# A change to a kernel

A Trainium2 kernel in Tile for eight cores. Each change is traced through the code before it is run; then its result is given, and at the end why.

## The inputs

From the reference program:

~~~python
kernel_name = 'mk_sandwich_d1_jaxref_r8_02f88b'
~~~

The reference program's inputs, by name, type and shape, before any split over the cores:

~~~text
L0_attn_x: bfloat16 [8, 512, 128]
L0_attn_W_in: bfloat16 [128, 128]
L0_attn_W_router: bfloat16 [4, 128]
L0_attn_W_kv: bfloat16 [256, 128]
L0_attn_W_beta: bfloat16 [128, 128]
L0_attn_b_beta: bfloat16 [4, 32]
L0_attn_W_q: bfloat16 [32, 128]
L0_attn_W_out: bfloat16 [128, 32]
L0_ffn_w1_w: bfloat16 [512, 128]
L0_ffn_w1_s: bfloat16 [512]
L0_ffn_w2_w: bfloat16 [512, 128]
L0_ffn_w2_s: bfloat16 [512]
L0_ffn_h1_w: bfloat16 [512, 512]
L0_ffn_h1_s: bfloat16 [512]
L0_ffn_h2_w: bfloat16 [512, 512]
L0_ffn_h2_s: bfloat16 [512]
L0_ffn_w3_w: bfloat16 [128, 512]
L0_ffn_w3_s: bfloat16 [128]
~~~

## The kernel

This version passes the check below.

~~~python
import numpy as np
import concourse.bass as bass
from concourse import mybir
from contextlib import ExitStack
dt = mybir.dt
A = mybir.AluOpType
F = mybir.ActivationFunctionType
AX = mybir.AxisListType.X
T = 512
NB = 4
NS = 32
WS = [96, 96, 96, 104, 120]
WO = [0, 96, 192, 288, 392]
NW = len(WS)
WM = max(WS)
G = 4
PC = 24
HD = 12
f32, f16, bf16 = dt.float32, dt.float16, dt.bfloat16
def input_shard_spec():
    return {"L0_attn_x": (("core_a", "core_b", "hbm"), None, None)}
def kernel(tc, ins, outs):
    nc = tc.nc
    x_in = ins["L0_attn_x"]
    g = lambda k: ins[k][:]
    V, S, PE, GP, SP = nc.vector, nc.scalar, nc.tensor, nc.gpsimd, nc.sync
    with ExitStack() as es:
        cst = es.enter_context(tc.sbuf_pool(name="cst", bufs=1))
        big = es.enter_context(tc.sbuf_pool(name="big", bufs=1))
        dram = es.enter_context(tc.tile_pool(name="dram", bufs=1, space=bass.MemoryType.DRAM))
        sps = es.enter_context(tc.psum_pool(name="sps", bufs=1))
        mps = es.enter_context(tc.psum_pool(name="mps", bufs=2))
        hps = es.enter_context(tc.psum_pool(name="hps", bufs=1))
        rps = [sps.tile([128, 512], f32, name=f"ps{k}")[:, 0:NS] for k in range(1)]
        def bank(dtype=f32, name="bank"):
            return mps.tile([128, 2048 // (4 if dtype == f32 else 2)], dtype, name=name, bufs=3 if name == "bank" else 2)
        def pbank(dtype=f32):
            return bank(dtype, "pbank")
        xs = big.tile([128, 4, 128], bf16, name="xs")
        xsrc = x_in[0].rearrange("(c p) d -> p c d", p=128)
        SP.dma_start(out=xs[:, 0], in_=xsrc[:, 0])
        misc = np.zeros((128, 128 + 120 + 122 + 1 + 16), np.float32)
        misc[:, 0:128] = np.eye(128)
        misc[:120, 128:248] = np.arange(120)[:, None] <= np.arange(120)[None, :]
        misc[:, 248:370] = np.arange(122)[None, :]
        misc[:, 370] = np.arange(128)
        misc[:, 371:387] = (np.arange(4)[None, :] < np.arange(4)[:, None]).reshape(1, 16)
        miscd = nc.inline_tensor(np.ascontiguousarray(misc))
        miscf = cst.tile([128, 387], f32, name="miscf")
        SP.dma_start(out=miscf[:, 0:128], in_=miscd[:, 0:128])
        GP.dma_start(out=miscf[:, 128:387], in_=miscd[:, 128:387])
        ident = miscf[:, 0:128]
        iotap = miscf[:, 370:371]
        trimask = miscf[:, 371:387]
        m16 = cst.tile([128, 370], f16, name="m16")
        ident16 = m16[:, 0:128]
        tri16 = m16[:, 128:248]
        iota0 = m16[:, 248:370]
        identb = cst.tile([128, 128], bf16, name="identb")
        V.tensor_copy(identb[:], ident)
        Mt = [big.tile([128, WM // 2, 2, 128], f16, name=f"M{h}") for h in range(2)]
        hist = big.tile([128, WM + 1, NS], f16, name="hist")
        histT = big.tile([128, 128, NS], f16, name="histT")
        Slast = big.tile([128, NS], f16, name="Slast")
        xres = big.tile([WM, NW, 128], bf16, name="xres")
        woT = big.tile([128, 128], f32, name="woT")
        w1s = big.tile([128, 1, 512], bf16, name="w1s")
        w2s = big.tile([128, 1, 512], bf16, name="w2s")
        h1s = big.tile([128, 4, 512], bf16, name="h1s")
        h2s = big.tile([128, 4, 512], bf16, name="h2s")
        w3s = big.tile([128, 4, 128], bf16, name="w3s")
        s3b = big.tile([128, 128], bf16, name="s3b")
        wkvT = big.tile([128, NB, 64], bf16, name="wkvT")
        wbT = big.tile([128, 128], bf16, name="wbT")
        bb = big.tile([128, 128], bf16, name="bb")
        qtok = big.tile([WM, NW, NS], f32, name="qtok")
        smh = big.tile([WM, NW, NB], f32, name="smh")
        act = big.tile([WM, NW, NB], f16, name="act")
        uw16 = big.tile([WM, NW, NB], f16, name="uw16")
        xtok = big.tile([WM, NW, 128], f16, name="xtok")
        mine = big.tile([WM, NW, 128], bf16, name="mine")
        halfm = big.tile([128, 4], f32, name="halfm")
        neghalf = big.tile([128, 4], f32, name="neghalf")
        V.memset(halfm[:], 0.5)
        V.memset(neghalf[:], -0.5)
        warm = big.tile([128, 1], f32, name="warm")
        GP.tensor_tensor(warm[:], halfm[:, 0:1], halfm[:, 0:1], op=A.pow)
        scrA = [dram.tile([NB, W, 2, NS], f16, name=f"scrA{w}") for w, W in enumerate(WS)]
        scrB = [dram.tile([NB, W, 2, NS], f16, name=f"scrB{w}") for w, W in enumerate(WS)]
        hd = [dram.tile([128, 128, NS], f16, name=f"hd{k}") for k in range(2)]
        sv = {}
        def rsqrt(pool, var, P, n, nm, eps=1e-5):
            v = pool.tile([128, n], f32, name=nm + "v")
            r = pool.tile([128, n], f32, name=nm + "r")
            V.tensor_scalar(v[0:P], var, eps, None, op0=A.add)
            sv["pow"] = GP.tensor_tensor(r[0:P], v[0:P], neghalf[0:P, 0:n], op=A.pow)
            return r
        wk = es.enter_context(tc.sbuf_pool(name="wk", bufs=2))
        wk1 = es.enter_context(tc.sbuf_pool(name="wk1", bufs=1))
        rot = {
            nm: [wk1.tile([128, NS], f16, name=f"{nm}{k}") for k in range(4)] for nm in ("U", "dZ", "th", "ct")
        }
        pst = es.enter_context(tc.sbuf_pool(name="pst", bufs=1))
        es2 = es.enter_context(ExitStack())
        stp = es2.enter_context(tc.sbuf_pool(name="stp", bufs=2))
        pes = es.enter_context(ExitStack())
        pro = pes.enter_context(tc.sbuf_pool(name="pro", bufs=1))
        wnat = pro.tile([128, 5, 128], bf16, name="wnat")
        S.dma_start(out=wnat[:, 0], in_=g("L0_attn_W_in")[:, :])
        SP.dma_start(out=wnat[0:32, 4], in_=g("L0_attn_W_q")[:, :])
        SP.dma_start(out=wnat[32:36, 4], in_=g("L0_attn_W_router")[:, :])
        S.dma_start(out=wnat[:, 1:3], in_=g("L0_attn_W_kv").rearrange("(a p) d -> p a d", p=128))
        S.dma_start(out=wnat[:, 3], in_=g("L0_attn_W_beta")[:, :])
        SP.dma_start(out=xs[:, 1:4], in_=xsrc[:, 1:4])
        S.dma_start(out=bb[:], in_=g("L0_attn_b_beta").rearrange("n i -> (n i)").partition_broadcast(128))
        wout = pro.tile([128, 32], bf16, name="wout")
        SP.dma_start(out=wout[:], in_=g("L0_attn_W_out")[:, :])
        st = pro.tile([128, 4, 6], f32, name="st")
        mv = pro.tile([128, 4, 2], f32, name="mv")
        xh = pro.tile([128, 4, 128], f32, name="xh")
        xhT = pro.tile([128, 512], f32, name="xhT")
        th0 = xh[:].rearrange("p c d -> p (c d)")
        xp = pro.tile([128, 560], f32, name="xp")
        winT = pro.tile([128, 128], f32, name="winT")
        wrq = pro.tile([128, 36], f32, name="wrq")
        lg = pro.tile([WM, NW, 4], f32, name="lg")
        mx = pro.tile([WM, NW], f32, name="mx")
        sm = pro.tile([WM, NW, 4], f32, name="sm")
        sms = pro.tile([WM, NW], f32, name="sms")
        cmp = pro.tile([WM, NW, 4, 4], f32, name="cmp")
        eq = pro.tile([WM, NW, 4, 4], f32, name="eq")
        rk = pro.tile([WM, NW, 4], f32, name="rk")
        uw = pro.tile([WM, NW, 4], f32, name="uw")
        def project(c0, c1, nm):
            for c in range(c0, c1):
                V.bn_stats(st[:, c], xs[:, c])
                V.bn_aggr(mv[:, c], st[:, c])
            rstd = rsqrt(pro, mv[:, c0:c1, 1], 128, c1 - c0, nm)
            pxt = bank()
            for c in range(c0, c1):
                V.tensor_scalar(
                    xh[:, c], xs[:, c], mv[:, c, 0:1], rstd[:, c - c0 : c - c0 + 1], op0=A.subtract, op1=A.mult
                )
                PE.transpose(pxt[:, c * 128 : (c + 1) * 128], xh[:, c], ident)
            r = slice(c0 * 128, c1 * 128)
            S.copy(xhT[:, r], pxt[:, r])
            pxp = bank()
            PE.matmul(pxp[:, r], winT[:], xhT[:, r], start=True, stop=True)
            S.activation(th0[:, r], pxp[:, r], F.Tanh, scale=0.5)
            V.scalar_tensor_tensor(xp[:, r], th0[:, r], 1.0, pxp[:, r], op0=A.add, op1=A.mult)
        def route(w0, w1):
            n_ = w1 - w0
            ws = slice(w0, w1)
            plq = bank()
            for w in range(w0, w1):
                PE.matmul(
                    plq[0:WM, w * 36 : w * 36 + 36], xp[:, WO[w] : WO[w] + WM], wrq[:], start=True, stop=True
                )
            lq = plq[0:WM, w0 * 36 : w1 * 36].rearrange("p (w c) -> p w c", c=36)
            V.tensor_copy(lg[:, ws], lq[:, :, 32:36])
            S.copy(qtok[:, ws], lq[:, :, 0:32])
            B4 = [WM, n_, 4]
            V.tensor_reduce(mx[:, ws], lg[:, ws], axis=AX, op=A.max)
            V.tensor_tensor(sm[:, ws], lg[:, ws], mx[:, ws].unsqueeze(2).to_broadcast(B4), op=A.subtract)
            S.activation(sm[:, ws], sm[:, ws], F.Exp)
            lgm = lg[:, ws].unsqueeze(2).to_broadcast([WM, n_, 4, 4])
            lgn = lg[:, ws].unsqueeze(3).to_broadcast([WM, n_, 4, 4])
            V.tensor_tensor(cmp[:, ws], lgm, lgn, op=A.is_gt)
            V.tensor_tensor(eq[:, ws], lgm, lgn, op=A.is_equal)
            eqf = eq[:, ws].rearrange("p c n m -> p c (n m)")
            V.tensor_tensor(eqf, eqf, trimask[0:WM].unsqueeze(1).to_broadcast([WM, n_, 16]), op=A.mult)
            V.tensor_tensor(cmp[:, ws], cmp[:, ws], eq[:, ws], op=A.add)
            V.tensor_reduce(rk[:, ws], cmp[:, ws], axis=AX, op=A.add)
            V.tensor_scalar(act[:, ws], rk[:, ws], 1.5, None, op0=A.is_lt)
            V.tensor_reduce(sms[:, ws], sm[:, ws], axis=AX, op=A.add)
            V.reciprocal(sms[:, ws], sms[:, ws])
            V.tensor_tensor(sm[:, ws], sm[:, ws], sms[:, ws].unsqueeze(2).to_broadcast(B4), op=A.mult)
            V.tensor_tensor(uw[:, ws], sm[:, ws], act[:, ws], op=A.mult)
            V.tensor_reduce(sms[:, ws], uw[:, ws], axis=AX, op=A.add)
            V.tensor_scalar(sms[:, ws], sms[:, ws], 1e-8, None, op0=A.add)
            V.reciprocal(sms[:, ws], sms[:, ws])
            V.tensor_tensor(uw16[:, ws], uw[:, ws], sms[:, ws].unsqueeze(2).to_broadcast(B4), op=A.mult)
            V.tensor_scalar(smh[:, ws], sm[:, ws], 0.5, None, op0=A.mult)
        def tokens(w):
            pxk = bank()
            PE.transpose(pxk[0:WM, 0:128], xp[:, WO[w] : WO[w] + WM], ident)
            S.copy(xtok[:, w], pxk[0:WM, 0:128])
        pwt = bank(bf16)
        PE.transpose(pwt[:, 0:128], wnat[:, 0], identb[:])
        PE.transpose(pwt[:, 128:164], wnat[0:36, 4], identb[0:36, 0:36])
        V.tensor_copy(winT[:], pwt[:, 0:128])
        V.tensor_scalar(wrq[:], pwt[:, 128:164], 0.5, None, op0=A.mult)
        V.tensor_copy(m16[:], miscf[:, 0:370])
        project(0, 1, "rx0")
        with tc.issue_after(sv["pow"].ins):
            for a in range(0, WM // 2, 12):
                GP.memset(Mt[0][:, a : a + 12].rearrange("p a b c -> p (a b c)").bitcast(f32), 0.0)
        tokens(0)
        route(0, 1)
        pwu = pbank(bf16)
        for a in range(3):
            PE.transpose(pwu[:, a * 128 : (a + 1) * 128], wnat[:, 1 + a], identb[:])
        V.tensor_scalar(wkvT[:].rearrange("p n k -> p (n k)"), pwu[:, 0:256], 0.5, None, op0=A.mult)
        V.tensor_scalar(wbT[:], pwu[:, 256:384], 0.5, None, op0=A.mult)
        def rest():
            V.memset(xp[:, 512:560], 0.0)
            project(1, 4, "rx1")
            for w in range(1, NW):
                tokens(w)
            route(1, NW)
            S.activation(warm[0:WM], sm[:, NW - 1, 0:1], F.Gelu)
            wo4 = pro.tile([128, 4, 32], bf16, name="wo4")
            V.tensor_copy(wo4[:], wout[:].unsqueeze(1).to_broadcast([128, 4, 32]))
            pwo = bank(bf16)
            PE.transpose(pwo[:, 0:128], wo4[:].rearrange("p a b -> p (a b)"), identb[:])
            V.tensor_copy(woT[:], pwo[:, 0:128])
        V.memset(Slast[:], 0.0)
        win = {}
        def prep(w):
            W = WS[w]
            WG = W + 1
            d = {}
            win[w] = d
            pcb = pbank()
            pc = pcb[:, 480:484]
            PE.matmul(pc[0:W], tri16[0:W, 0:W], act[0:W, w], start=True, stop=True)
            for n in range(4):
                PE.matmul(
                    pcb[:, n * W : (n + 1) * W],
                    act[0:W, w, n : n + 1].to_broadcast([W, 128]),
                    tri16[0:W, 0:W],
                    start=True,
                    stop=True,
                )
            yield
            posA = wk.tile([WM, 4], f32, name="posA")
            V.tensor_tensor(posA[0:W], pc[0:W], act[0:W, w], op=A.mult)
            pcv = pcb[:, 0 : 4 * W].rearrange("p (n t) -> p n t", n=4)
            cm = wk.tile([1, 1], f32, name="cm")
            ci = wk.tile([1, 1], dt.int32, name="ci")
            V.tensor_reduce(cm[:], pcv[0:1, :, W - 1], axis=AX, op=A.max)
            Gm = wk1.tile([WM, 4, WM + 2], f16, name="Gm")
            yield
            d["ci"] = ci
            V.tensor_copy(ci[:], cm[:])
            pos = wk.tile([128, 4 * WM], f16, name="pos", bufs=1)
            S.copy(pos[:, 0 : 4 * W], pcb[:, 0 : 4 * W])
            for n in range(4):
                V.tensor_scalar(
                    Gm[0:W, n, 0:WG], iota0[0:W, 0:WG], posA[0:W, n : n + 1], None, op0=A.is_equal
                )
                yield
            px = pbank()
            for n in range(4):
                PE.matmul(px[:, n * W : n * W + W], xtok[0:W, w], Gm[0:W, n, 1:WG], start=True, stop=True)
            pw = px[:, 480:488].rearrange("p (z n) -> p z n", z=2)
            for n in range(4):
                for z in range(2):
                    PE.matmul(
                        pw[0:W, z, n : n + 1],
                        Gm[0:W, n, 1 - z : 1 - z + W],
                        uw16[0:W, w, n : n + 1],
                        start=True,
                        stop=True,
                    )
            yield
            xc = wk1.tile([128, 4 * WM], f16, name="xc")
            S.copy(xc[:, 0 : 2 * W], px[:, 0 : 2 * W])
            oh = wk.tile([128, 4, WM], f16, name="oh", bufs=3)
            d["oh"] = oh
            yield
            S.copy(xc[:, 2 * W : 4 * W], px[:, 2 * W : 4 * W])
            wc = wk.tile([WM, 2, 4], f32, name="wc")
            V.tensor_copy(wc[0:W], pw[0:W])
            yield
            xcn = lambda n: xc[:, n * W : n * W + W]
            pk = pbank()
            for n in range(4):
                PE.matmul(pk[0:W, n * 64 : n * 64 + 64], xcn(n), wkvT[:, n], start=True, stop=True)
            for n in range(4):
                PE.matmul(
                    pk[0:W, 256 + n * 32 : 288 + n * 32],
                    xcn(n),
                    wbT[:, n * 32 : n * 32 + 32],
                    start=True,
                    stop=True,
                )
            wb = wk1.tile([WM, 2, 4, 32], f32, name="wb")
            V.tensor_copy(
                wb[0:W].rearrange("p z n i -> p (z n) i"),
                wc[0:W].rearrange("p z n -> p (z n)").unsqueeze(2).to_broadcast([W, 8, 32]),
            )
            yield
            kv = pk[0:W, 0:256].rearrange("p (n k j) -> p n k j", n=4, k=2)
            ksq = wk1.tile([WM, 4, 32], f32, name="ksq")
            S.activation(ksq[0:W], kv[:, :, 0], F.Square)
            yield
            ss = wk.tile([WM, 4], f32, name="ss")
            V.tensor_reduce(ss[0:W], ksq[0:W], axis=AX, op=A.add)
            nrm = wk.tile([WM, 4], f32, name="nrm")
            GP.tensor_tensor(nrm[0:W], ss[0:W], halfm[0:W], op=A.pow)
            yield
            zb = wk1.tile([WM, 128], f32, name="zb")
            V.tensor_tensor(zb[0:W], pk[0:W, 256:384], bb[0:W], op=A.add)
            yield
            tA = wk1.tile([WM, 4, 2, 32], f16, name="tA")
            tB = wk1.tile([WM, 4, 2, 32], f16, name="tB")
            S.activation(zb[0:W], zb[0:W], F.Tanh, scale=0.5)
            yield
            z4 = zb[0:W].rearrange("p (n i) -> p n i", n=4)
            V.tensor_scalar(zb[0:W], zb[0:W], 0.5, 0.5, op0=A.mult, op1=A.add)
            S.mul(tB[0:W, :, 0], kv[:, :, 1], -1.0)
            yield
            V.tensor_tensor(tA[0:W, :, 0], z4, wb[0:W, 1], op=A.mult)
            yield
            V.tensor_tensor(tA[0:W, :, 1], z4, tA[0:W, :, 0], op=A.subtract)
            SP.dma_start(
                out=scrA[w][:].rearrange("n p q i -> p n (q i)"), in_=tA[0:W].rearrange("p n q i -> p n (q i)")
            )
            yield
            V.tensor_scalar(nrm[0:W], nrm[0:W], 1e-6, None, op0=A.add)
            yield
            V.reciprocal(nrm[0:W], nrm[0:W])
            yield
            kn = wk.tile([WM, 4, 32], f16, name="kn")
            sv["kn"] = V.tensor_tensor(
                kn[0:W], kv[:, :, 0], nrm[0:W].unsqueeze(2).to_broadcast([W, 4, 32]), op=A.mult
            )
            yield
            (V.tensor_copy if w == 0 else S.copy)(tB[0:W, :, 1], kn[0:W])
            SP.dma_start(
                out=scrB[w][:].rearrange("n p q i -> p n (q i)"), in_=tB[0:W].rearrange("p n q i -> p n (q i)")
            )
            ptk = pbank(f16)
            PE.transpose(ptk[:, 0:W], kn[0:W].rearrange("p n i -> p (n i)"), ident16[0:W, 0:W])
            ptw = pbank()
            PE.transpose(ptw[:, 0:W], wb[0:W, 0].rearrange("p n i -> p (n i)"), ident[0:W, 0:W])
            yield
            kncol = wk.tile([128, WM], f16, name="kncol")
            wkcol = wk.tile([128, WM], f16, name="wkcol")
            okcol = wk.tile([128, WM], f16, name="okcol")
            wcol = wk.tile([128, WM], f32, name="wcol")
            omw = wk.tile([128, WM], f32, name="omw")
            S.mul(kncol[:, 0:W], ptk[:, 0:W], -1.0)
            S.copy(wcol[:, 0:W], ptw[:, 0:W])
            yield
            V.memset(wkcol[:, 0:1], 0.0)
            V.tensor_tensor(wkcol[:, 1:W], kncol[:, 1:W], wcol[:, 0 : W - 1], op=A.mult)
            GP.tensor_tensor(okcol[:, 0:W], kncol[:, 0:W], wkcol[:, 0:W], op=A.subtract)
            GP.tensor_scalar(omw[:, 0:W], wcol[:, 0:W], -1.0, 1.0, op0=A.mult, op1=A.add)
            d.update(kncol=kncol, wkcol=wkcol, okcol=okcol, wcol=wcol, omw=omw)
            d["bcb"] = wk.tile([128, WM, 2, NS], f16, name="bcb")
            d["KV"] = wk.tile([128, WM, NS], f16, name="KV")
            d["mc"] = {}
            d["ready"] = True
            yield
            for n in range(4):
                V.tensor_scalar(oh[:, n, 0:W], pos[:, n * W : n * W + W], iotap, None, op0=A.is_equal)
                yield
        def fetchb(w, a, b):
            SP.dma_start(
                out=win[w]["bcb"][:, a:b].rearrange("p t q i -> p (t q i)"),
                in_=scrA[w][:, a:b].rearrange("n t q i -> n (t q i)").unsqueeze(1).to_broadcast([4, 32, (b - a) * 64]),
            )
        def fetch(w, a, b):
            d = win[w]
            H = WS[w] // 2
            half = int(a >= H)
            if ("stg", half) not in d:
                d["stg", half] = stp.tile([128, WM // 2, 2, NS], f16, name="stg")
            SP.dma_start(
                out=d["stg", half][:, a - half * H : b - half * H].rearrange("p t q i -> p (t q i)"),
                in_=scrB[w][:, a:b].rearrange("n t q i -> n (t q i)").unsqueeze(1).to_broadcast([4, 32, (b - a) * 64]),
            )
        def build(w, a, b):
            d = win[w]
            L = b - a
            H = WS[w] // 2
            half = int(a >= H)
            stg = d["stg", half][:, a - half * H : b - half * H]
            mc = stp.tile([128, PC, 2, NS], f16, name="mc")
            d["mc"][a] = mc
            h = (L + 1) // 2
            for lo, hi in ((0, h), (h, L)):
                cb = lambda c: c[:, a + lo : a + hi].unsqueeze(2).to_broadcast([128, hi - lo, NS])
                GP.tensor_tensor(d["KV"][:, a + lo : a + hi], stg[:, lo:hi, 0], cb(d["kncol"]), op=A.mult)
                yield
                GP.tensor_tensor(mc[:, lo:hi, 1], stg[:, lo:hi, 1], cb(d["wkcol"]), op=A.mult)
                yield from idle(2)
                GP.tensor_tensor(mc[:, lo:hi, 0], stg[:, lo:hi, 1], cb(d["okcol"]), op=A.mult)
                yield from idle(2)
        def build0(b):
            d = win[0]
            stg = d["stg", 0]
            V.tensor_tensor(
                d["KV"][:, 0:b], stg[:, 0:b, 0], d["kncol"][:, 0:b].unsqueeze(2).to_broadcast([128, b, NS]), op=A.mult
            )
            for E, z, c in ((V, 0, "okcol"), (GP, 1, "wkcol")):
                for n in range(4):
                    sl = slice(32 * n, 32 * n + 32)
                    E.tensor_tensor(
                        Mt[0][sl, 0:b, z, sl],
                        stg[sl, 0:b, 1],
                        d[c][sl, 0:b].unsqueeze(2).to_broadcast([32, b, NS]),
                        op=A.mult,
                    )
        def idle(n):
            for _ in range(n):
                yield
        def spread(w, a, b):
            H = WS[w] // 2
            h = 0 if a < H else 1
            mc = win[w]["mc"][a]
            for n in range(4):
                sl = slice(32 * n, 32 * n + 32)
                SP.dma_start(out=Mt[h][sl, a - h * H : b - h * H, :, sl], in_=mc[sl, 0 : b - a])
        def pieces(w, half):
            W = WS[w]
            lo, hi = (0, W // 2) if half == 0 else (W // 2, W)
            return [(a, min(a + PC, hi)) for a in range(lo, hi, PC)]
        def step(w, s, last):
            d = win[w]
            W = WS[w]
            H = W // 2
            M = Mt[0][:, s] if s < H else Mt[1][:, s - H]
            bcb = d["bcb"]
            prev = sv["S1"]
            pt = rps[0]
            U, dZ, th, ct = (rot[nm][s % 4][:] for nm in ("U", "dZ", "th", "ct"))
            PE.matmul(pt, ident16, d["KV"][:, s], start=True, stop=False)
            if s == 0:
                dZ0 = rot["dZ"][3][:]
                V.tensor_tensor(dZ0, prev, bcb[:, 0, 1], op=A.mult)
                PE.matmul(pt, M[:, 0], prev, start=False, stop=False)
                PE.matmul(pt, ident16, dZ0, start=False, stop=True)
            else:
                PE.matmul(pt, M[:, 0], sv["S2"], start=False, stop=False)
                PE.matmul(pt, ident16, sv["dZ"], start=False, stop=False)
                PE.matmul(pt, M[:, 1], sv["th"], start=False, stop=False)
                PE.matmul(pt, ident16, sv["ct"], start=False, stop=True)
            if s < W - 1:
                V.tensor_tensor(dZ, prev, bcb[:, s + 1, 1], op=A.mult)
            S.activation(th, pt, F.Tanh)
            S.activation(U, prev, F.Copy, scale=d["omw"][:, s : s + 1])
            if s < W - 1:
                V.tensor_tensor(ct, th, bcb[:, s + 1, 0], op=A.mult)
            if s == 0:
                S.copy(hist[:, 0], prev)
            dst = hist[:, s + 1]
            V.scalar_tensor_tensor(dst, th, d["wcol"][:, s : s + 1], U, op0=A.mult, op1=A.add)
            if last:
                V.scalar_tensor_tensor(Slast[:], th, d["wcol"][:, s : s + 1], U, op0=A.mult, op1=A.add)
            sv.update(S2=prev, S1=dst, th=th, dZ=dZ, ct=ct)
        def flush(w, a, b):
            SP.dma_start(out=hd[w % 2][a:b].rearrange("q p i -> p q i"), in_=hist[:, a:b])
        def stats(src, P):
            st_ = wk.tile([128, 6], f32, name="lnst")
            mv_ = wk.tile([128, 2], f32, name="lnmv")
            V.bn_stats(st_[0:P], src)
            yield
            V.bn_aggr(mv_[0:P], st_[0:P])
            yield
            return mv_[0:P, 0:1], rsqrt(wk, mv_[0:P, 1:2], P, 1, "ln")[0:P]
        def layernorm(src, dst, P):
            mean, r_ = yield from stats(src, P)
            yield from idle(2)
            V.tensor_scalar(dst, src, mean, r_, op0=A.subtract, op1=A.mult)
        def layernorm_add(src, dst, P, add):
            mean, r_ = yield from stats(src, P)
            yc = wk1.tile([WM, 128], f32, name="yc")
            V.tensor_scalar(yc[0:P], src, mean, None, op0=A.subtract)
            yield from idle(2)
            V.scalar_tensor_tensor(dst, yc[0:P], r_, add, op0=A.mult, op1=A.add)
        def hload(w, a, b):
            SP.dma_start(out=histT[a:b], in_=hd[w % 2][a:b])
        def prods(P):
            return [pst.tile([128, NS // 2, NB, NS], f16, name=f"prod{k}")[0:P] for k in range(2)]
        def readout(w, sq):
            W = WS[w]
            oh = win[w]["oh"]
            prod = prods(WM)
            hf = histT[0 : W + 1].rearrange("p (n j) i -> p n j i", n=4)
            def gather(ph, j0, half):
                for n in (0, 1) if half == 0 else (2, 3):
                    PE.matmul(
                        ph[0:W, :, n], oh[0 : W + 1, n, 0:W], hf[:, n, j0 : j0 + 4], start=True, stop=True
                    )
            def newph():
                return hps.tile([128, 4, NB, NS], f32, name="ph", bufs=2)
            def accum(q):
                PE.matmul(
                    sq[0:W],
                    ident16[0:W, 0:W],
                    prod[(q % 8) // 4][0:W, q // 8 * 4 + q % 4].rearrange("p n i -> p (n i)"),
                    start=(q == 0),
                    stop=(q == 31),
                )
            pa = newph()
            gather(pa, 0, 0)
            gather(pa, 0, 1)
            yield
            for j0 in range(0, 32, 8):
                pb = newph()
                for q in range(6):
                    if q < 2:
                        gather(pb, j0 + 4, q)
                    elif q > 3 and j0 < 24:
                        if q == 4:
                            pa = newph()
                        gather(pa, j0 + 8, q - 4)
                    if 0 < q < 5:
                        accum(j0 + q - 1)
                    if q > 2:
                        accum(j0 + q + 1)
                    if q == 0 and j0:
                        accum(j0 - 1)
                    if q < 4:
                        j = j0 + q
                        V.tensor_scalar(
                            prod[0][0:W, j0 // 2 + q], pa[0:W, q], qtok[0:W, w, j : j + 1], None, op0=A.mult
                        )
                    if q > 1:
                        j = j0 + 2 + q
                        S.activation(
                            prod[1][0:W, j0 // 2 + q - 2], pb[0:W, q - 2], F.Copy, scale=qtok[0:W, w, j : j + 1]
                        )
                    yield
            accum(31)
            yield
        def readout_last(w, sq):
            W = WS[w]
            oh = win[w]["oh"]
            prod = prods(WM)
            hi = histT[0 : W + 1].rearrange("p x i -> p (x i)").rearrange("p (i x) -> p i x", i=NS)
            for a in range(4):
                pt = (pbank if a < 2 else bank)(f16)
                for b in range(8):
                    PE.transpose(pt[0 : W + 1, b * 128 : b * 128 + 128], hist[:, 0 : W + 1, a * 8 + b], ident16)
                (S.copy if a % 2 else V.tensor_copy)(
                    hi[:, a * 8 : a * 8 + 8].rearrange("p i x -> p (i x)"), pt[0 : W + 1]
                )
            hf = hi.rearrange("p i (n j) -> p n j i", n=4)
            for q in range(8):
                ph = hps.tile([128, 4, NB, NS], f32, name="ph", bufs=2) if q % 2 else pbank().rearrange(
                    "p (j n i) -> p j n i", j=4, n=NB
                )
                for n in range(4):
                    PE.matmul(
                        ph[0:W, :, n], oh[0 : W + 1, n, 0:W], hf[:, n, q * 4 : q * 4 + 4], start=True, stop=True
                    )
                pr = prod[q // 4][0:W, q % 4 * 4 : q % 4 * 4 + 4]
                qs = qtok[0:W, w, q * 4 : q * 4 + 4]
                if q in (1, 4, 6):
                    for j in range(4):
                        S.activation(pr[:, j], ph[0:W, j], F.Copy, scale=qs[:, j : j + 1])
                else:
                    V.tensor_tensor(
                        pr.rearrange("p j n i -> p j (n i)"),
                        ph[0:W].rearrange("p j n i -> p j (n i)"),
                        qs.unsqueeze(2).to_broadcast([W, 4, 128]),
                        op=A.mult,
                    )
                for j in range(4):
                    PE.matmul(
                        sq[0:W],
                        ident16[0:W, 0:W],
                        pr[:, j].rearrange("p n i -> p (n i)"),
                        start=(q == 0 and j == 0),
                        stop=(q == 7 and j == 3),
                    )
            yield
        def post(w):
            W = WS[w]
            sq = bank()[:, 0:128]
            yield from (readout if w + 1 < NW else readout_last)(w, sq)
            sg = wk1.tile([WM, 128], f32, name="sg")
            s2 = wk1.tile([WM, 128], f32, name="s2")
            S.activation(s2[0:W], sq[0:W], F.Square)
            s2v = s2[0:W].rearrange("p (n i) -> p n i", n=4)
            yield
            V.tensor_tensor(s2v, s2v, smh[0:W, w].unsqueeze(2).to_broadcast([W, 4, 32]), op=A.mult)
            S.activation(sg[0:W], sq[0:W], F.Tanh, scale=0.5)
            yield
            V.scalar_tensor_tensor(sg[0:W], sg[0:W], 1.0, s2[0:W], op0=A.add, op1=A.mult)
            yield
            po = bank()
            PE.transpose(po[:, 0:W], sg[0:W], ident[0:W, 0:W])
            oT = wk1.tile([128, WM], f32, name="oT")
            S.copy(oT[:, 0:W], po[:, 0:W])
            yield
            py = bank()
            PE.matmul(py[0:W, 0:128], oT[:, 0:W], woT[:], start=True, stop=True)
            yield
            x1 = wk.tile([WM, 128], f32, name="x1")
            yield from layernorm_add(py[0:W, 0:128], x1[0:W], W, xres[0:W, w])
            yield
            xh2 = wk.tile([WM, 128], f16, name="xh2")
            yield from layernorm(x1[0:W], xh2[0:W], W)
            yield
            pz = bank(f16)
            PE.transpose(pz[:, 0:W], xh2[0:W], ident16[0:W, 0:W])
            z = wk.tile([128, WM], f16, name="z")
            S.copy(z[:, 0:W], pz[:, 0:W])
            yield
            p1, p2 = bank(), bank()
            sl_ = wk1.tile([128, 4 * WM], f32, name="sl_")
            ha = wk.tile([128, 4 * WM], f16, name="ha")
            rr = [slice(m * W, (m + 1) * W) for m in range(4)]
            hh = [slice(0, 2 * W), slice(2 * W, 4 * W)]
            for m in range(4):
                PE.matmul(p1[:, rr[m]], w1s[:, 0, m * 128 : (m + 1) * 128], z[:, 0:W], start=True, stop=True)
            yield
            for m in range(4):
                PE.matmul(p2[:, rr[m]], w2s[:, 0, m * 128 : (m + 1) * 128], z[:, 0:W], start=True, stop=True)
            S.activation(sl_[:, hh[0]], p1[:, hh[0]], F.Tanh, scale=0.5)
            yield
            S.activation(sl_[:, hh[1]], p1[:, hh[1]], F.Tanh, scale=0.5)
            yield
            for r in hh:
                V.scalar_tensor_tensor(sl_[:, r], sl_[:, r], 1.0, p1[:, r], op0=A.add, op1=A.mult)
                yield
            for r in hh:
                V.tensor_tensor(ha[:, r], sl_[:, r], p2[:, r], op=A.mult)
                yield
            for wt in (h1s, h2s):
                hb = wk.tile([128, 4 * WM], f16, name="hb")
                pab = (bank(), bank())
                def mm(m, kk):
                    PE.matmul(
                        pab[m // 2][:, rr[m % 2]],
                        wt[:, kk, m * 128 : (m + 1) * 128],
                        ha[:, rr[kk]],
                        start=(kk == 0),
                        stop=(kk == 3),
                    )
                for m in range(4):
                    for kk in range(4):
                        mm(m, kk)
                    if m == 2:
                        S.activation(hb[:, hh[0]], pab[0][:, hh[0]], F.Gelu)
                    yield
                S.activation(hb[:, hh[1]], pab[1][:, hh[0]], F.Gelu)
                yield
                ha = hb
            pf = bank()
            for kk in range(4):
                PE.matmul(
                    pf[0:W, 0:128], ha[:, kk * W : (kk + 1) * W], w3s[:, kk], start=(kk == 0), stop=(kk == 3)
                )
            yield
            yield from layernorm_add(pf[0:W, 0:128], mine[0:W, w], W, x1[0:W])
        def ffn_weights():
            for nm, t_ in (("w1", w1s), ("w2", w2s), ("h1", h1s), ("h2", h2s), ("w3", w3s)):
                SP.dma_start_transpose(out=t_[:], in_=g(f"L0_ffn_{nm}_w")[:, :])
        def scales_load():
            sc = prods(128)[0].rearrange("p a b c -> p (a b c)").bitcast(bf16).rearrange("p (k o) -> p k o", k=4)
            for k, nm in enumerate(("w1", "w2", "h1", "h2")):
                SP.dma_start(out=sc[:, k], in_=g(f"L0_ffn_{nm}_s").partition_broadcast(128))
            SP.dma_start(out=s3b[:], in_=g("L0_ffn_w3_s").partition_broadcast(128))
            return sc
        def ffn_scales_gp():
            GP.tensor_scalar(sc[:, 1], sc[:, 1], 0.5, None, op0=A.mult)
            yield
            for k, t_ in enumerate((w1s, w2s)):
                for hf in range(2):
                    r = slice(hf * 256, hf * 256 + 256)
                    GP.tensor_tensor(t_[:, 0, r], t_[:, 0, r], sc[:, k, r], op=A.mult)
                    yield
            for q in range(4):
                GP.tensor_tensor(w3s[:, q], w3s[:, q], s3b[:], op=A.mult)
                yield
        def ffn_scales():
            for k, t_ in ((2, h1s), (3, h2s)):
                for kk in range(4):
                    for q in range(4):
                        r = slice(q * 128, q * 128 + 128)
                        V.tensor_tensor(t_[:, kk, r], t_[:, kk, r], sc[:, k, r], op=A.mult)
                        yield
        ffn_weights()
        sc = scales_load()
        posts = []
        V.memset(mine[:].rearrange("p w d -> p (w d)"), 0.0)
        def run(*gens):
            for g_ in gens:
                for _ in g_:
                    pass
        def loads(w):
            for p in pieces(w, 1):
                yield from build(w, *p)
                spread(w, *p)
            if w == 0:
                posts.append(ffn_scales())
                yield from ffn_scales_gp()
            while w + 1 < NW and not win.get(w + 1, {}).get("ready"):
                yield
            if w + 1 < NW:
                W1 = WS[w + 1]
                fetch(w + 1, 0, W1 // 2)
                fetchb(w + 1, 0, W1)
                yield from idle(5)
                for p in pieces(w + 1, 0):
                    yield from build(w + 1, *p)
                fetch(w + 1, W1 // 2, W1)
        run(prep(0))
        first = [(0, 8), (8, 24), (24, 48)]
        for p in first:
            fetch(0, *p)
            fetchb(0, *p)
        build0(8)
        for p in first[1:]:
            run(build(0, *p))
            spread(0, *p)
        fetch(0, 48, 96)
        fetchb(0, 48, 96)
        with tc.issue_after(sv["kn"].ins):
            rest()
            GP.memset(hist[:], 0.0)
            for a in range(0, WM // 2, 12):
                GP.memset(Mt[1][:, a : a + 12].rearrange("p a b c -> p (a b c)").bitcast(f32), 0.0)
        for w in range(NW):
            SP.dma_start(out=xres[0 : WS[w], w], in_=x_in[0, WO[w] : WO[w] + WS[w]])
        pes.close()
        ET = mybir.EngineType
        ms = es.enter_context(ExitStack())
        ms.enter_context(tc.manual_schedule(engines={ET.PE, ET.Activation, ET.DVE, ET.SP, ET.Pool}))
        sv.update(S1=Slast[:])
        for w in range(NW):
            W = WS[w]
            H = W // 2
            ld = loads(w)
            pr = prep(w + 1) if w + 1 < NW else iter(())
            for s in range(H):
                if s == H - 1:
                    run(pr, ld)
                step(w, s, s == H - 1)
                if s % 8 == 7 and w + 1 < NW:
                    flush(w, s - 7, s + 1)
                next(ld, None)
                slots = 2 - int(next(pr, 0) is None)
                ready = posts if s >= HD else posts[:-1]
                for g_ in list(ready[:slots]):
                    if next(g_, 0) is not None:
                        posts.remove(g_)
                if s == H - 6:
                    cnt = nc.values_load(win[w]["ci"][0:1, 0:1], min_val=0, max_val=W)
            if w + 1 < NW:
                flush(w, H - H % 8, H + 1)
                hload(w, 0, H + 1)
                for p in pieces(w + 1, 0):
                    spread(w + 1, *p)
            with ExitStack() as nest:
                for s0 in range(H, W, G):
                    nest.enter_context(tc.If(cnt > s0))
                    for s in range(s0, s0 + G):
                        step(w, s, s == s0 + G - 1)
            sv.update(S1=Slast[:], S2=None)
            if w + 1 < NW:
                flush(w, H + 1, W + 1)
                hload(w, H + 1, W + 1)
                posts.append(post(w))
        def share(w0, w1, nm):
            every = evp.tile([WM, 8, w1 - w0, 128], bf16, name=nm)
            with tc.collective(replica_groups=[list(range(8))], shared_outs=[every[:]], sems=1) as cc:
                (recv,) = cc.sems
                cc.remote_dma_broadcast_einops(
                    every[:].rearrange("p r w d -> p r (w d)"),
                    mine[:, w0:w1].rearrange("p w d -> p (w d)"),
                    remote_sem=recv,
                    repeat="R p f -> S p R f",
                )
                cc.wait_inc(recv, 16, acquire=[every[:]])
            for w in range(w0, w1):
                (SP if w % 2 else S).dma_start(
                    out=outs[0][:, WO[w] : WO[w] + WS[w]].rearrange("b p d -> p b d"),
                    in_=every[0 : WS[w], :, w - w0],
                )
        ms.close()
        es2.close()
        evp = es.enter_context(tc.sbuf_pool(name="evp", bufs=1))
        run(*posts)
        share(0, NW - 1, "every0")
        run(post(NW - 1))
        share(NW - 1, NW, "every1")
~~~

## The check

Each version is built for the chip and then run in the instruction-level simulator with its race detector on. The run must end, and the outputs must be finite and agree with the reference within bounds. A version can fail by a data race, a semaphore race, a deadlock, NaN or inf, wrong values, a read of memory that it has not written, or a refusal by the build. The simulator fills memory that was never written with NaN and refuses most reads of bytes that still belong to an earlier tile. Tile gives a tile its slot at its first write; tiles of one tag take their slots in the order in which the code first writes them, while other ready work may be reordered; a deadlock over slots is found when the kernel is built.

## Change 1, to the kernel above

~~~diff
--- before.py
+++ after.py
@@ -451,6 +451,8 @@
             if last:
                 V.scalar_tensor_tensor(Slast[:], th, d["wcol"][:, s : s + 1], U, op0=A.mult, op1=A.add)
             sv.update(S2=prev, S1=dst, th=th, dZ=dZ, ct=ct)
+        def hbank():
+            return hps.tile([128, 4, NB, NS], f32, name="ph", bufs=2)[:].rearrange("p j n i -> p (j n i)")
         def flush(w, a, b):
             SP.dma_start(out=hd[w % 2][a:b].rearrange("q p i -> p q i"), in_=hist[:, a:b])
         def stats(src, P):
@@ -533,21 +535,26 @@
             prod = prods(WM)
             hi = histT[0 : W + 1].rearrange("p x i -> p (x i)").rearrange("p (i x) -> p i x", i=NS)
             for a in range(4):
-                pt = (pbank if a < 2 else bank)(f16)
+                pt = pbank(f16) if a % 2 else hbank().bitcast(f16)
                 for b in range(8):
                     PE.transpose(pt[0 : W + 1, b * 128 : b * 128 + 128], hist[:, 0 : W + 1, a * 8 + b], ident16)
                 (S.copy if a % 2 else V.tensor_copy)(
                     hi[:, a * 8 : a * 8 + 8].rearrange("p i x -> p (i x)"), pt[0 : W + 1]
                 )
+                yield
             hf = hi.rearrange("p i (n j) -> p n j i", n=4)
-            for q in range(8):
-                ph = hps.tile([128, 4, NB, NS], f32, name="ph", bufs=2) if q % 2 else pbank().rearrange(
-                    "p (j n i) -> p j n i", j=4, n=NB
-                )
+            phs = []
+            def gather(q):
+                ph = (pbank() if q % 2 else hbank()).rearrange("p (j n i) -> p j n i", j=4, n=NB)
+                phs.append(ph)
                 for n in range(4):
                     PE.matmul(
                         ph[0:W, :, n], oh[0 : W + 1, n, 0:W], hf[:, n, q * 4 : q * 4 + 4], start=True, stop=True
                     )
+            for q in range(3):
+                gather(q)
+            for q in range(8):
+                ph = phs[q]
                 pr = prod[q // 4][0:W, q % 4 * 4 : q % 4 * 4 + 4]
                 qs = qtok[0:W, w, q * 4 : q * 4 + 4]
                 if q in (1, 4, 6):
@@ -560,6 +567,8 @@
                         qs.unsqueeze(2).to_broadcast([W, 4, 128]),
                         op=A.mult,
                     )
+                if q + 3 < 8:
+                    gather(q + 3)
                 for j in range(4):
                     PE.matmul(
                         sq[0:W],
@@ -568,40 +577,8 @@
                         start=(q == 0 and j == 0),
                         stop=(q == 7 and j == 3),
                     )
-            yield
-        def post(w):
-            W = WS[w]
-            sq = bank()[:, 0:128]
-            yield from (readout if w + 1 < NW else readout_last)(w, sq)
-            sg = wk1.tile([WM, 128], f32, name="sg")
-            s2 = wk1.tile([WM, 128], f32, name="s2")
-            S.activation(s2[0:W], sq[0:W], F.Square)
-            s2v = s2[0:W].rearrange("p (n i) -> p n i", n=4)
-            yield
-            V.tensor_tensor(s2v, s2v, smh[0:W, w].unsqueeze(2).to_broadcast([W, 4, 32]), op=A.mult)
-            S.activation(sg[0:W], sq[0:W], F.Tanh, scale=0.5)
-            yield
-            V.scalar_tensor_tensor(sg[0:W], sg[0:W], 1.0, s2[0:W], op0=A.add, op1=A.mult)
-            yield
-            po = bank()
-            PE.transpose(po[:, 0:W], sg[0:W], ident[0:W, 0:W])
-            oT = wk1.tile([128, WM], f32, name="oT")
-            S.copy(oT[:, 0:W], po[:, 0:W])
-            yield
-            py = bank()
-            PE.matmul(py[0:W, 0:128], oT[:, 0:W], woT[:], start=True, stop=True)
-            yield
-            x1 = wk.tile([WM, 128], f32, name="x1")
-            yield from layernorm_add(py[0:W, 0:128], x1[0:W], W, xres[0:W, w])
-            yield
-            xh2 = wk.tile([WM, 128], f16, name="xh2")
-            yield from layernorm(x1[0:W], xh2[0:W], W)
-            yield
-            pz = bank(f16)
-            PE.transpose(pz[:, 0:W], xh2[0:W], ident16[0:W, 0:W])
-            z = wk.tile([128, WM], f16, name="z")
-            S.copy(z[:, 0:W], pz[:, 0:W])
-            yield
+                yield
+        def ffn(W, z):
             p1, p2 = bank(), bank()
             sl_ = wk1.tile([128, 4 * WM], f32, name="sl_")
             ha = wk.tile([128, 4 * WM], f16, name="ha")
@@ -642,6 +619,75 @@
                 S.activation(hb[:, hh[1]], pab[1][:, hh[0]], F.Gelu)
                 yield
                 ha = hb
+            return ha
+        def ffn_last(W, z):
+            sl_ = wk1.tile([128, 4 * WM], f32, name="sl_")
+            ha = wk.tile([128, 4 * WM], f16, name="ha")
+            rr = [slice(m * W, (m + 1) * W) for m in range(4)]
+            hh = [slice(0, 2 * W), slice(2 * W, 4 * W)]
+            p1 = (pbank(), pbank())
+            p2 = (hbank(), hbank())
+            for wt, pp in ((w1s, p1), (w2s, p2)):
+                for m in range(4):
+                    PE.matmul(
+                        pp[m // 2][:, rr[m % 2]], wt[:, 0, m * 128 : (m + 1) * 128], z[:, 0:W], start=True, stop=True
+                    )
+            for h in range(2):
+                S.activation(sl_[:, hh[h]], p1[h][:, hh[0]], F.Tanh, scale=0.5)
+                V.scalar_tensor_tensor(sl_[:, hh[h]], sl_[:, hh[h]], 1.0, p1[h][:, hh[0]], op0=A.add, op1=A.mult)
+                V.tensor_tensor(ha[:, hh[h]], sl_[:, hh[h]], p2[h][:, hh[0]], op=A.mult)
+            for wt in (h1s, h2s):
+                hb = wk.tile([128, 4 * WM], f16, name="hb")
+                pab = (bank(), bank()) if wt is h1s else (pbank(), pbank())
+                for h in range(2):
+                    for m in range(4):
+                        for kk in (2 * h, 2 * h + 1):
+                            PE.matmul(
+                                pab[m // 2][:, rr[m % 2]],
+                                wt[:, kk, m * 128 : (m + 1) * 128],
+                                ha[:, rr[kk]],
+                                start=(kk == 0),
+                                stop=(kk == 3),
+                            )
+                for h in range(2):
+                    S.activation(hb[:, hh[h]], pab[h][:, hh[0]], F.Gelu)
+                ha = hb
+            yield
+            return ha
+        def post(w):
+            W = WS[w]
+            sq = bank()[:, 0:128]
+            yield from (readout if w + 1 < NW else readout_last)(w, sq)
+            sg = wk1.tile([WM, 128], f32, name="sg")
+            s2 = wk1.tile([WM, 128], f32, name="s2")
+            S.activation(s2[0:W], sq[0:W], F.Square)
+            s2v = s2[0:W].rearrange("p (n i) -> p n i", n=4)
+            yield
+            V.tensor_tensor(s2v, s2v, smh[0:W, w].unsqueeze(2).to_broadcast([W, 4, 32]), op=A.mult)
+            S.activation(sg[0:W], sq[0:W], F.Tanh, scale=0.5)
+            yield
+            V.scalar_tensor_tensor(sg[0:W], sg[0:W], 1.0, s2[0:W], op0=A.add, op1=A.mult)
+            yield
+            po = bank()
+            PE.transpose(po[:, 0:W], sg[0:W], ident[0:W, 0:W])
+            oT = wk1.tile([128, WM], f32, name="oT")
+            S.copy(oT[:, 0:W], po[:, 0:W])
+            yield
+            py = bank()
+            PE.matmul(py[0:W, 0:128], oT[:, 0:W], woT[:], start=True, stop=True)
+            yield
+            x1 = wk.tile([WM, 128], f32, name="x1")
+            yield from layernorm_add(py[0:W, 0:128], x1[0:W], W, xres[0:W, w])
+            yield
+            xh2 = wk.tile([WM, 128], f16, name="xh2")
+            yield from layernorm(x1[0:W], xh2[0:W], W)
+            yield
+            pz = bank(f16)
+            PE.transpose(pz[:, 0:W], xh2[0:W], ident16[0:W, 0:W])
+            z = wk.tile([128, WM], f16, name="z")
+            S.copy(z[:, 0:W], pz[:, 0:W])
+            yield
+            ha = yield from (ffn if w + 1 < NW else ffn_last)(W, z)
             pf = bank()
             for kk in range(4):
                 PE.matmul(
@@ -758,6 +804,8 @@
                 flush(w, H + 1, W + 1)
                 hload(w, H + 1, W + 1)
                 posts.append(post(w))
+        es2.close()
+        evp = es.enter_context(tc.sbuf_pool(name="evp", bufs=1))
         def share(w0, w1, nm):
             every = evp.tile([WM, 8, w1 - w0, 128], bf16, name=nm)
             with tc.collective(replica_groups=[list(range(8))], shared_outs=[every[:]], sems=1) as cc:
@@ -770,14 +818,17 @@
                 )
                 cc.wait_inc(recv, 16, acquire=[every[:]])
             for w in range(w0, w1):
-                (SP if w % 2 else S).dma_start(
+                SP.dma_start(
                     out=outs[0][:, WO[w] : WO[w] + WS[w]].rearrange("b p d -> p b d"),
                     in_=every[0 : WS[w], :, w - w0],
                 )
+        tail = post(NW - 1)
+        for _ in range(4):
+            next(tail)
+        for g_ in posts:
+            for _ in g_:
+                next(tail, None)
+        share(0, NW - 1, "every0")
+        run(tail)
+        share(NW - 1, NW, "every1")
         ms.close()
-        es2.close()
-        evp = es.enter_context(tc.sbuf_pool(name="evp", bufs=1))
-        run(*posts)
-        share(0, NW - 1, "every0")
-        run(post(NW - 1))
-        share(NW - 1, NW, "every1")
~~~

### Trace

1. The hunks, in order.
 - `hbank()` is new: tag `ph` of `hps` (2 banks), flattened to [128, 512] f32.
 - `readout_last`: transposes alternate `hbank().bitcast(f16)` and `pbank(f16)`, with a `yield` after each. Gathers run three ahead, and there is a `yield` per `q`.
 - The `post` front part moves below and `ffn` is split out. `ffn_last` is new: p1 in `pbank`, p2 in `hbank`, h1 in `bank`, h2 in `pbank`.
 - `es2.close()` and `evp` move before `share`, while `ms` is open.
 - Output DMAs all go on SP.
 - Tail: `post(NW - 1)` gets four steps, then one step after each step of the remaining posts, then share, the rest, and share. `ms.close()` comes last, so all of this is in the manual schedule of PE, Activation, DVE, SP and Pool.

2. `hbank().bitcast(f16)`: 512 f32 become 1024 f16, and eight transposes at `b * 128` end at 1024, one 2 KiB bank. The output dtype equals that of `hist`, f16, as a PE transpose needs. Each run is 128 f16, even and starting on a 4-byte boundary, which the Trainium skill (PSUM) requires for elements to land at their own addresses. Closed.

3. Do the look-ahead gathers overrun two slots per tag? Up front: q0 in ph, q1 in pbank, q2 in ph. After the product of q=0 comes `gather(3)` in the second pbank slot, since the transposes of a=1 and a=3 are already copied out. After the product of q=1 comes `gather(4)` in ph, and q0's only reader was the product at q=0, already issued. At q=4, `gather(7)` takes the pbank of q=5 or q=3; q=3 is read. No later reader is needed by any write. Closed.

4. Does `ffn_last` overrun a tag? p1 takes both pbank slots and p2 both ph slots. The h1 pair takes two bank slots; `pz` is already copied to `z`. The h2 pair takes pbank again, after p1's last reads (the `scalar_tensor_tensor` lines). In the h loop, kk=0,1 for all m precedes kk=2,3, so two accumulation groups share a bank: m=0 and m=1 in `pab[0]`. For kk=0 of m=1 the start flag clears the bank's written bits (Trainium skill, PSUM) after m=0 has done kk=0 and kk=1. Next, m=0 with kk=2 has no start: its bits are clear, so it would overwrite its partial sum instead of adding. That is a real fault: the sum of m=0 would lose kk=0,1, and likewise m=2 in `pab[1]`. The old `ffn` finishes all kk for one m first and has no such overlap. On a chip this gives wrong values.

5. Where does the remaining post stand when the tail starts? Yields of `post(3)`:
 - `readout`: 1 + 4*6 + 1 = 26.
 - Square 27, Tanh 28, product 29, oT 30, py 31.
 - `layernorm_add`: 32 to 35; then 36.
 - `layernorm`: 37 to 40; then 41; z 42.
 - `ffn`: p1 43, p2 44, Tanh 45, two at 46 and 47, two at 48 and 49; two layers of five, to 59.
 - pf 60.
 - Last `layernorm_add`: bn_stats 61, bn_aggr 62, `rsqrt` and `yc` written in call 63, idle at 63 and 64. Call 65 reads `yc` and ends.

6. Which posts are alive, window by window? `prep` has 27 yields, so `slots` is 1 for s=0..26 and 2 after.
 - w=0: `loads` yields 20 times in the builds, so `ffn_scales` is appended at s=20 and takes 28 of its 32 steps.
 - w=1: it ends at s=4; `post(0)` gets s=12..47, 36 steps.
 - w=2: `post(0)` gets 12 + 15 to reach 63, then ends at s=28; `post(1)` gets s=27..47, 21 steps.
 - w=3 (H=52): `post(1)` goes to 33, then 48, and ends at s=43; `post(2)` gets s=27..51, 25 steps.
 - w=4 (H=60): `pr = iter(())` makes `next(pr, 0)` return 0, so slots is 2. `post(2)` gets 12 alone and ends at s=39. `post(3)` is in `ready` from s=12 on and gets s=12..59, 48 steps.
 
 So `posts` holds only `post(3)`, at yield 48.

7. Tail steps of `post(4)`: transposes 1 to 4, q loop 5 to 12, Square 13, Tanh 14, product 15, oT 16, py 17, bn_stats 18, bn_aggr 19. Call 20 runs `rsqrt` and `V.tensor_scalar(yc[0:P], ...)`; idle at 20 and 21; call 22 reads `yc`. The loop `for _ in g_: next(tail, None)` pairs post step k with tail step k - 44: 49 with 5, 56 with 12, 63 with 19, 64 with 20.

8. Bank slots over this stretch: `sq` is first written at tail 5, after step 49 has read p2 for the last time. The h1 pair at 50 and 52 fills the tag to three. The h2 pair at 55 and 57 reuses banks whose Gelu reads precede them. `sq` is last read at tail 14. At 60, `pf` comes, then `po` at tail 16 and `py` at tail 17: three at most. Closed. `histT` and `prod` are last read by `post(3)` in its first 26 steps, before the tail's writes.

9. Do the single-slot `wk1` tiles survive the pairing? `sg`, `s2` and `oT` of `post(3)` are read by step 30. `yc` is `wk1.tile([WM, 128], f32, name="yc")`, bufs=1. The order issued is:
 - call 63 of `post(3)`: V writes its `yc`;
 - call 64: idle;
 - tail call 20: V writes the tail's `yc`;
 - call 65 of `post(3)`: `V.scalar_tensor_tensor(dst, yc[0:P], r_, add, ...)` reads the old `yc`.

 The tail's first write needs the only slot, which frees once the old tile's last reader is done. That reader is behind this write on the same engine. DVE is in the manual schedule and `ms.close()` comes after, so the order cannot change; the VectorE queue is strict FIFO (Trainium skill, TensorE page). The write waits for ever.

10. Could the count miss by one? The clash holds for `post(3)` at 45 to 48: at 47 tail call 20 follows call 63, and at 46 or 45 the post's `yc` write falls inside the tail's life of `yc` (calls 20 to 22). Only 49 or more, or 44 or less, escapes. `post(3)` gets exactly s=12..59, and `post(1)` ended eight steps before window 3 did, so 48 stands.

11. Others: `lnst`, `lnmv`, `lnv`, `lnr` and `x1` have two slots, with one held by each post. `stp` closes after its last readers are issued. Output DMAs on SP are ordinary and wait for the collective. Nothing further there.

12. Weighed: the slot cycle on `yc` is certain and is found at the build, before any value is computed. The overlapping accumulation groups in `ffn_last` would matter only if the kernel ran. The forecast is a deadlock over the single `yc` slot.

Verdict before the run: it deadlocks (chance of passing: 3 in 100).

### Result

The version deadlocked.

~~~text
concourse.bass_interp.DeadlockException: Deadlock detected!
Tile yc_7564 (needed by I-7565, InstTensorScalarPtr from kernel.py::473) is waiting for a slot of tag 'yc' (without tag= or offset=, a tile's tag is its name) of pool 'wk1' (bufs=1); all of that tag's slots are held by yc_7557.
If the tiles on a line above must be live at the same time, raise bufs= for their tag or give some of them another tag.
Core 0, ins I-7566, InstTensorScalarPtr from kernel.py::475 deadlocked waiting for instruction I-7565, InstTensorScalarPtr from kernel.py::473 to start in instruction I-7566
Core 0, ins I-7571, InstRemoteDMABroadcastHostgenTriggerAnt from kernel.py::813 deadlocked waiting for instruction I-7566, InstTensorScalarPtr from kernel.py::475 to complete in instruction I-7571
Core 0, ins I-7572, InstRemoteWaitInc from kernel.py::819 deadlocked waiting for instruction I-7571, InstRemoteDMABroadcastHostgenTriggerAnt from kernel.py::813 to complete in instruction I-7572
Core 0, ins I-7573, InstDMACopy from kernel.py::821 deadlocked waiting for instruction I-7572, InstRemoteWaitInc from kernel.py::819 to complete in instruction I-7573
Core 0, ins I-7573, InstDMACopy from kernel.py::821 deadlocked waiting for instruction I-7571, InstRemoteDMABroadcastHostgenTriggerAnt from kernel.py::813 to complete in instruction I-7573
Core 0, ins I-7574, InstDMACopy from kernel.py::821 deadlocked waiting for instruction I-7572, InstRemoteWaitInc from kernel.py::819 to complete in instruction I-7574
Core 0, ins I-7574, InstDMACopy from kernel.py::821 deadlocked waiting for instruction I-7571, InstRemoteDMABroadcastHostgenTriggerAnt from kernel.py::813 to complete in instruction I-7574
Core 0, ins I-7574, InstDMACopy from kernel.py::821 deadlocked waiting for instruction I-7573, InstDMACopy from kernel.py::821 to start in instruction I-7574
~~~

## Trying a fix

Step 9 found the deadlock: yc_7557 is the tile of post(3), I-7565 the tail's write at call 20, I-7566 post(3)'s read behind it on VectorE. Two slots cure it. Step 4's overlapping groups in `ffn_last` are mended too: each bank finishes one group before starting its next.

~~~diff
--- before.py
+++ after.py
@@ -470,5 +470,5 @@
         def layernorm_add(src, dst, P, add):
             mean, r_ = yield from stats(src, P)
-            yc = wk1.tile([WM, 128], f32, name="yc")
+            yc = wk1.tile([WM, 128], f32, name="yc", bufs=2)
             V.tensor_scalar(yc[0:P], src, mean, None, op0=A.subtract)
             yield from idle(2)
@@ -640,6 +640,6 @@
                 hb = wk.tile([128, 4 * WM], f16, name="hb")
                 pab = (bank(), bank()) if wt is h1s else (pbank(), pbank())
-                for h in range(2):
-                    for m in range(4):
+                for j, h in ((0, 0), (0, 1), (1, 0), (1, 1)):
+                    for m in (j, j + 2):
                         for kk in (2 * h, 2 * h + 1):
                             PE.matmul(
~~~

Two `yc` tiles are the most alive together, so the tail's write no longer waits. The slot adds 512 bytes per partition to roughly 204 KiB, under about 208 KiB. In `ffn_last` m=0 and m=2 finish all four kk before m=1 and m=3 start. The `bank` tag peaks at three. The remaining risk is the collective inside the manual schedule, which the deadlock kept from running. Chance of passing: 83 in 100.

The patched version passed the check.

The run confirms that with both hunks the kernel builds and its values agree; the patched version was not run on a chip. The second `yc` slot cures the deadlock. No run tested the new matmul order alone. That order gives up part of the half-first split: m=1 and m=3 take kk=0,1 only after m=0 and m=2 have used the second half of `ha`. Finishing `post(3)` before tail call 20 would also free `yc`, at the cost of overlap.

## Why change 1 failed

A tile of a bufs=1 tag gets its slot only after the old tile's last read. Under `manual_schedule`, that read must therefore be issued before the next tile's first write on the same engine, where that engine is in the manual schedule. The rule comes from the message and the code's fixed order. In the passing kernel `ms.close()` and `run(*posts)` came before `run(post(NW - 1))`, so `post(3)` had issued its last read of `yc` first.

On a chip. The build stops while the instructions are being ordered, so no program exists and nothing reaches a chip.

The trace in hindsight. The forecast was right, and by the real cause. Step 9 decided it, on the counts of steps 5 to 7, which recount correctly.

Step 3 is false in "takes the pbank of q=5 or q=3": `gather(7)` reuses the slot of q=3; q=5 is still unread then.

Step 9 is false in that `oT` of `post(3)` is read by step 30: `oT` is written at call 30 and read by the `py` matmul at call 31. That is still long before the tail's writes, so nothing turns on it.

Step 10 is false in "Only 49 or more, or 44 or less, escapes": 16 to 19 calls clash too, with the first `yc` of `post(3)`, written at call 34 and read at call 36. The actual 48 stands.

The second fault, the overlapping groups of step 4, is real by the Trainium skill's PSUM page, but no run showed it: the first run stopped at the deadlock. The patched version lacks it: it finishes m=0 before m=1 starts in `pab[0]`, and m=2 before m=3 in `pab[1]`.

The results settle the step count of `post(3)` only as consistent with 48.

To carry over. When a change interleaves two generators inside a manual schedule, pair their calls by number. Check for each tag that the last use of the tile whose slot is taken does not stand behind the new tile's first write, on the same engine or through a chain of waits. With bufs=1 that tile is the tag's previous one.
